# A change to a kernel

A Trainium2 kernel in raw Bass. Each change is traced through the code before it is run; then its result is given, and at the end why.

## The inputs

From the reference program:

~~~python
kernel_name = 'mk_adaln_ffn_d2_seqx_r8_a4fa26'
~~~

The reference program's inputs, by name, type and shape:

~~~text
x: float32 [4, 256, 128]
cond_1024: float32 [4, 128]
L0_cond_w_q: float32 [128, 128]
L0_cond_b_q: float32 [128]
L0_cond_w_k: float32 [128, 128]
L0_cond_b_k: float32 [128]
L0_cond_w_v: float32 [128, 128]
L0_cond_b_v: float32 [128]
L0_cond_w_o: float32 [128, 128]
L0_cond_b_o: float32 [128]
L0_cond_w_f1: float32 [128, 512]
L0_cond_b_f1: float32 [512]
L0_cond_w_f2: float32 [512, 128]
L0_cond_b_f2: float32 [128]
L0_cond_w_ada: float32 [128, 768]
L0_cond_b_ada: float32 [768]
L0_ffn_gate_w: float32 [64, 128]
L0_ffn_gate_bias: float32 [64]
L0_ffn_We_gate: float32 [64, 128, 64]
L0_ffn_We_up: float32 [64, 128, 64]
L0_ffn_We_down: float32 [64, 64, 128]
L0_ffn_Ws_gate: float32 [128, 64]
L0_ffn_Ws_up: float32 [128, 64]
L0_ffn_Ws_down: float32 [64, 128]
L1_cond_base_up: float32 [128, 128]
L1_cond_base_down: float32 [128, 128]
L1_cond_ln_gamma: float32 [128]
L1_cond_ln_beta: float32 [128]
L1_cond_W1: float32 [128, 128]
L1_cond_bias1: float32 [128]
L1_cond_W2: float32 [128, 4096]
L1_cond_bias2: float32 [4096]
L1_ffn_w_gate: float32 [384, 128]
L1_ffn_w_up: float32 [384, 128]
L1_ffn_w_down: float32 [128, 384]
~~~

## The kernel

This version passes the check below. Parts that the changes do not touch are left out, as marked.

~~~python
import math
from contextlib import ExitStack
import numpy as np
import concourse.bass as bass
from concourse import mybir
F32 = mybir.dt.float32
F32R = mybir.dt.float32r
I32 = mybir.dt.int32
ALU = mybir.AluOpType
ACT = mybir.ActivationFunctionType
X = mybir.AxisListType.X
EPS = 1e-7
MAX_TANH = float(np.float32(1.0 - 1e-5))
A_MAX = math.atanh(MAX_TANH)
# ... lines 15 to 17 left out
RSQRT_GUESS = float(0x5F3759DF)
INV_SQRT_LEAD = 0.2740593615314377
# ... lines 20 to 25 left out
def program(nc, a, out, cw_dram):
    x_d = a["x"].rearrange("b s d -> (b s) d")
    B, S, D = a["x"].shape
    TOK = B * S
    P = 128
    NT = TOK // P
# ... lines 32 to 34 left out
    FF = a["L0_cond_w_f1"].shape[1]
    KF = FF // P
    NE = a["L0_ffn_gate_w"].shape[0]
    NG = 8
    EG = NE // NG
# ... lines 40 to 45 left out
    HALF = 512
    PAIRS = NE // 2
    RING = 4
    WS = 4
    LAG = 3
# ... lines 51 to 56 stand in the diff
            return ctx.enter_context(nc.sbuf_tensor(name, shape, dt))
        sems = {}
        def sem(name):
            if name not in sems:
                sems[name] = ctx.enter_context(nc.semaphore(name))
            return sems[name]
        PS = ctx.enter_context(nc.psum_tensor("PS", [P, 8, HALF], F32))
        ident = sb("ident", [P, P])
        ones = sb("ones", [P, P])
        magic = sb("magic", [P, 1])
        magic_neg = sb("magic_neg", [P, 1])
# ... lines 68 to 79 left out
        w_f1 = sb("w_f1", [P, FF])
        FW = sb("FW", [P, KF, 2 * D + 1])
        GF = sb("GF", [P, 3 * D + 2])
        b_f2 = sb("b_f2", [P, D])
        gate_w = sb("gate_w", [NE, D])
        gate_wT = sb("gate_wT", [P, NE])
        gate_b = sb("gate_b", [P, NE])
# ... lines 87 to 104 left out
        uT = sb("uT", [P, TOK])
        xT = sb("xT", [P, TOK])
        SQ = sb("SQ", [P, 3 * NT * D])
# ... lines 108 to 110 left out
        pexp = sb("pexp", [P, 4, 2 * HALF])
# ... lines 112 to 114 left out
        st = sb("st", [P, 64, NT])
# ... lines 116 to 118 left out
        nh = sb("nh", [P, 4, 3 * NT * NH + 3 * NT])
        ar, wv, x1, tmp = (pexp[:, i, :].rearrange("p (t d) -> p t d", t=NT) for i in range(4))
        w2 = BIG2[:, :]
        qs = BIG1[:, 0, :].rearrange("p (t h c d) -> p t h c d", t=NT, h=NH, c=4)
        ks = BIG1[:, 1, :].rearrange("p (t h c d) -> p t h c d", t=NT, h=NH, c=4)
        vs = BIG2[:, :].rearrange("p (t h c) -> p t h c", t=NT, h=NH)
        gram, fold1, bsq = GF[:, 0:D], GF[:, 2 * D + 1:3 * D + 1], GF[:, 3 * D + 1:3 * D + 2]
        fold0_g = GF[:, D:2 * D + 1]
        F2_BANKS = (4, 5, 0)
        def f2_of(t, c0=0, c1=D):
            return PS[:, F2_BANKS[t // 3], t % 3 * (D + 4) + c0:t % 3 * (D + 4) + c1]
        ringw = BIG1[:, 0, 0:RING * 3 * P].rearrange("p (s k n) -> p s k n", s=RING, k=3)
        ringc = BIG1[:, 1, :].rearrange("p (s n) -> p s n", s=RING)
        sil = SQ[:, 0:2 * HALF].rearrange("p (s n) -> p s n", s=2)
        tb = SQ[:, 2 * HALF:4 * HALF].rearrange("p (s n) -> p s n", s=2)
        hb = SQ[:, 4 * HALF:6 * HALF].rearrange("p (s n) -> p s n", s=2)
        hsplit = qkT[:, :, :, :, :].rearrange("p a b g n -> p (a b g n)")\
            .rearrange("p (s c n) -> p s c n", s=4, c=2)
        hTs = sb("hTs", [P, 2, TOK], F32R)
# ... lines 138 to 145 stand in the diff
        c_cond = sb("c_cond", [B, D])
        csq = sb("csq", [B, D])
        cst = sb("cst", [B, 16])
        cT = sb("cT", [P, B])
        hcT = sb("hcT", [P, B])
        nhf = nh[:, :, :].rearrange("p a n -> p (a n)")
        low = nhf[:, 0:HALF].rearrange("p (k b r) -> p k b r", k=4, b=B)
        lowT = nhf[:, HALF:2 * HALF].rearrange("p (k n) -> p k n", k=4)
        oaf = o_acc[:, :, :, :].rearrange("p t h c -> p (t h c)")
        down_e = oaf[:, 0:HALF].rearrange("p (b n) -> p b n", b=B)
        up_e = oaf[:, HALF:2 * HALF].rearrange("p (b n) -> p b n", b=B)
# ... lines 157 to 161 left out
        gateI, upI, g2I, sgI = (v.bitcast(I32) for v in (gateF, upF, g2F, sgF))
        midT = ar[:, :, :].rearrange("p t d -> p (t d)")
# ... lines 164 to 166 left out
        res = ar
        table_scratch = sb("table_scratch", [P, 1])
# ... lines 169 to 183 left out
        HT = 4
        W = HT * NH
        def qk_parts(n, k):
            tiles = slice(HT * n, HT * n + HT)
# ... lines 188 to 191 left out
        def head_values(n, k):
            hr = 3 * (W + HT)
            f = nh[:, 1, n * hr + k * W:n * hr + (k + 1) * W].unsqueeze(2).to_broadcast([P, W, HD])
            return qkv[:, k, HT * n:HT * n + HT, :].rearrange("p t (h d) -> p (t h) d", d=HD), f
        def v_rows(n):
            return vs[:, HT * n:HT * n + HT, :, 0:HD].rearrange("p t h d -> p (t h) d")
# ... lines 198 to 208 left out
        def pair_mix(sp, j, e0):
            for k in range(2):
                sp.dma_start(ringc[64 * k:64 * k + 64, j, :],
                             cw_dram[bass.ds(e0 + k, 1), :].to_broadcast([64, TOK]))\
                    .then_inc(sem(f"mix_loaded{j}"), 16)
        @block.sync
        def _(sp):
# ... lines 216 to 253 left out
            sp.wait_ge(sem("cwT_ready"), 4)
            sp.dma_start(cw_dram[0:2 * RING, :], cwT[0:2 * RING, :]).then_inc(sem("cw_first"), 16)
            sp.dma_start(cw_dram[2 * RING:NE, :], cwT[2 * RING:NE, :]).then_inc(sem("cw_stored"), 16)
# ... lines 257 to 260 left out
            with sp.Fori(0, PAIRS // RING - 1) as it:
                for j in range(RING):
                    sp.wait_ge(sem("w_split"), RING * it + j + 1)
                    pair_weights(sp, j, 2 * (RING * (it + 1) + j))
                    sp.wait_ge(sem("h_done"), 2 * (RING * it + j + 1))
# ... lines 266 to 272 left out
        def _(pool):
            G = nc.gpsimd
            G.memset(ident[:, :], 0.0).then_inc(sem("pool_a"), 1)
            G.memset(ones[:, :], 1.0).then_inc(sem("ones_ready"), 1)
            G.memset(magic[:, :], ROUND).then_inc(sem("ones_ready"), 1)
            G.memset(magic_neg[:, :], -ROUND).then_inc(sem("ones_ready"), 1)
# ... lines 279 to 311 left out
            pool.wait_ge(sem("ar_ready"), NT)
            G.memset(low, 0.0).then_inc(sem("low_zero"), 1)
            def split_low(p, j):
                pool.wait_ge(sem("w_high"), p + 1)
                G.tensor_tensor(wsplit[:, j, :, 1, :], ringw[:, j, :, :], wsplit[:, j, :, 0, :].bitcast(F32),
                                ALU.subtract).then_inc(sem("w_split"), 1)
# ... lines 318 to 331 left out
        def _(pe):
# ... lines 333 to 341 left out
            T.transpose(PS[:, 5, 0:B], cond[:, :], ident[0:B, 0:B]).then_inc(sem("condT_mm"), 1)
# ... lines 343 to 354 left out
            T.transpose(PS[:, 5, P:P + NE], gate_w[:, :], ident[0:NE, 0:NE]).then_inc(sem("bup_mm"), 1)
# ... lines 356 to 380 left out
            def qk_transposes(n):
                t, src = n // 2, (qs, ks)[n % 2]
                pe.wait_ge(sem(("qks_ready", "qks_second")[t // HT]), n % 2 + 1)
# ... lines 384 to 428 left out
            T.transpose(PS[:, 1, 0:B], c_cond[:, :], ident[0:B, 0:B]).then_inc(sem("cT_mm"), 1)
# ... lines 430 to 462 left out
            def wo(n):
                pe.wait_ge(sem("ohT_ready"), n + 1)
                for t in range(HT * n, HT * n + HT):
                    m = T.matmul(PS[:, 2 + n, (t % 4) * P:(t % 4 + 1) * P], uT[:, t * P:(t + 1) * P], w_o[:, :],
# ... lines 467 to 471 left out
            for k in range(KF):
                m = T.transpose(PS[:, 4, k * P:(k + 1) * P], w_f1[:, k * P:(k + 1) * P], ident[:, :])
# ... lines 474 to 476 left out
            for i in range(9):
                m = T.transpose(PS[:, 5 + i // 4, (i % 4) * P:(i % 4 + 1) * P], q_w[:, i, :], ident[:, :])
            m.then_inc(sem("wqT_mm"), 1)
            def keep_clock(bank, count):
                for _ in range(count):
                    T.matmul(PS[:, bank, :], ident[:, :], w_f1[:, :], start=True, stop=True)
            keep_clock(3, 2)
# ... lines 484 to 494 left out
            pe.wait_ge(sem("ar_ready"), NT)
# ... lines 496 to 507 left out
            for n in range(2):
                pe.wait_ge(sem(("uT_ready", "uT_second")[n]), 4)
                T.matmul(PS[:, 2 + n, :], gram, uT[:, n * HALF:(n + 1) * HALF], start=True, stop=True)\
                    .then_inc(sem("y_mm"), 1)
            row_norms(1)
            for t in range(NT):
                if t % 4 == 0:
                    pe.wait_ge(sem("z_ready"), t // 4 + 1)
                m = T.matmul(PS[:, 7, t:t + 1], SQ[:, TOK + t * P:TOK + (t + 1) * P], ones[:, 0:1],
# ... lines 517 to 525 stand in the diff
            m.then_inc(sem("lowT_mm"), 1)
            pe.wait_ge(sem("lowT_ready"), 1)
            pe.wait_ge(sem("ar_ready"), NT + 1)
            for b in range(B):
                r0 = 32 * b
                T.matmul(PS[:, 4 + b, 0:P], lowT[r0:r0 + R, 2, :], lowT[r0:r0 + R, 3, :], start=True, stop=True)
# ... lines 532 to 537 stand in the diff
                if t % 4 == 0:
                    pe.wait_ge(sem("hT_ready"), t // 4 + 1)
                m = T.matmul(PS[:, 4, t * NE:(t + 1) * NE], hT[:, t * P:(t + 1) * P], gate_wT[:, :],
                             start=True, stop=True)
            m.then_inc(sem("route_mm"), 1)
            pe.wait_ge(sem("ld_sh"), 48)
            for par in range(2):
                tok = slice(par * HALF, (par + 1) * HALF)
                T.matmul(PS[0:64, par, :], ws_gate[:, :], hT[:, tok], start=True, stop=True).then_inc(sem("gate_mm"), 1)
                T.matmul(PS[0:64, 2 + par, :], ws_up[:, :], hT[:, tok], start=True, stop=True)\
# ... lines 548 to 554 left out
            def gate_up(q, par, j, first=False):
                x = hTs[:, :, par * HALF:(par + 1) * HALF]
                pe.wait_ge(sem("silu_done"), q - 1)
                three_pass(PS[:, par, :], wsplit[:, j, 0, :, :], x, P, True, True).then_inc(sem("gate_mm"), 1)
                pe.wait_ge(sem("t_done"), q - 1)
                three_pass(PS[:, 2 + par, :], wsplit[:, j, 1, :, :], x, P, True, True).then_inc(sem("up_mm"), 1)
            def down(q, slot, par, j, stop=False):
                pe.wait_ge(sem("lo_done"), q - 1)
                three_pass(PS[:, 4 + par, :], wsplit[:, j, 2, :, :], hsplit[:, slot, :, :], P, False, stop, True)\
                    .then_inc(sem("down_mm"), 1)
            UNITS = 2 * PAIRS
            STEP = 8
            pe.wait_ge(sem("hTs_low"), 2)
            pe.wait_ge(sem("w_split"), 1)
            for r in range(2):
                gate_up(r + 2, r, 0)
            for par in range(2):
# ... lines 572 to 581 stand in the diff
                    if turn > 0:
                        pe.wait_ge(sem("cwT_ready"), 2 * turn - 1 + n)
                    for t in range(HT):
                        c = slice(t * P, (t + 1) * P)
                        if experts is None:
                            m = T.transpose(PS[0:NE, 6 + n, c], tmp[:, HT * n + t, 0:NE], ident[:, :])
                        else:
                            for i, e in enumerate(experts):
                                m = T.matmul(PS[64 * i:64 * i + 64, 6 + n, c],
# ... lines 591 to 607 stand in the diff
                        pe.wait_ge(sem("w_split"), STEP // 2 * it + (k + LAG) // 2 + 1)
                    gate_up(STEP * it + k + LAG + 2, (k + LAG) % 2, (k + LAG) // 2 % WS)
                    down(STEP * it + k + 2, k % 4, k % 2, k // 2 % WS)
            for k in range(STEP):
                r = UNITS - STEP + k
                if k + LAG < STEP:
                    if (k + LAG) % 2 == 0:
                        pe.wait_ge(sem("w_split"), (r + LAG) // 2 + 1)
                    gate_up(r + LAG + 2, (k + LAG) % 2, (k + LAG) // 2 % WS)
                down(r + 2, k % 4, k % 2, k // 2 % WS, stop=(k >= STEP - 2))
# ... lines 618 to 632 left out
            for t in range(NT):
                m = T.transpose(PS[:, 4 + t // 4, (t % 4) * P:(t % 4 + 1) * P], x1T[:, t * P:(t + 1) * P], ident[:, :])
                if t % 4 == 3:
                    m.then_inc(sem("x1tok_mm"), 1)
            def spread_max(i):
                pe.wait_ge(sem("pmax_ready"), i + 1)
                T.transpose(PS[:, 7, (i % 4) * P:(i % 4 + 1) * P], gmx[:, i:i + 1].to_broadcast([P, P]), ident[:, :])\
                    .then_inc(sem("max_mm"), 1)
            def keep_clock(count):
                for _ in range(count):
                    T.matmul(PS[:, 6, :], ident[:, :], x1T[:, 0:HALF], start=True, stop=True)
            keep_clock(2)
            spread_max(0)
            keep_clock(2)
            for n in range(2 * MI):
# ... lines 648 to 651 left out
                T.matmul(PS[:, n, :], q_wT[:, 3 + n // 2, :], cq[:, n % 2 * HALF:(n % 2 + 1) * HALF],
                         start=True, stop=True).then_inc(sem("g_mm"), 1)
            for n in range(2 * MI):
                pe.wait_ge(sem("g_copied"), n // 2 + 1)
                T.matmul(PS[:, n, :], q_wT[:, n // 2, :], cq[:, n % 2 * HALF:(n % 2 + 1) * HALF],
# ... lines 657 to 673 left out
        def _(act):
            A = nc.scalar
            def copy_out(dst, bank, mm, value, done):
                act.wait_ge(sem(mm), value)
                A.activation(dst, PS[:, bank, :], ACT.Copy).then_inc(sem(done), 1)
            def tile_squares(src, region, row, done, ready):
                for t in range(NT):
                    act.wait_ge(sem(ready[0]), ready[1] + t)
                    A.activation(SQ[:, region * TOK + t * D:region * TOK + (t + 1) * D], src[:, t, :], ACT.Square,
                                 accum_out=st[:, row, t:t + 1]).then_inc(sem(done), 1)
# ... lines 684 to 686 left out
            A.activation(condT[:, :], PS[:, 5, 0:B], ACT.Copy).then_inc(sem("condT_ready"), 1)
            def norm_logs(k):
                act.wait_ge(sem("clipped_ready"), k + 1)
                A.activation(st[:, 8, :], st[:, 7, :], ACT.Ln, bias=ones[:, 0:1]).then_inc(sem("ln_ready"), 1)
                A.activation(st[:, 9, :], st[:, 7, :], ACT.Ln, bias=ones[:, 0:1], scale=-1.0)\
                    .then_inc(sem("ln_ready"), 1)
            def modulated(k):
# ... lines 694 to 699 left out
                A.activation(SQ[:, 0:HALF], uT[:, 0:HALF], ACT.Square).then_inc(sem("squ_ready"), 1)
# ... lines 701 to 707 left out
            A.activation(base_upT[:, :], PS[:, 5, 0:P], ACT.Copy).then_inc(sem("bup_ready"), 1)
            A.activation(gate_wT[:, :], PS[:, 5, P:P + NE], ACT.Copy).then_inc(sem("bup_ready"), 1)
# ... lines 710 to 716 left out
            A.activation(cT[:, :], PS[:, 1, 0:B], ACT.Copy).then_inc(sem("cT_ready"), 1)
            for k in range(2):
                act.wait_ge(sem("qk_scaled"), k + 1)
                v, hi, lo = qk_parts(0, k)
                A.activation(hi.bitcast(F32R), v, ACT.Copy).then_inc(sem("qk_high"), 1)
            def second_high(k):
                act.wait_ge(sem("second_scaled"), k + 1)
                v, hi, lo = qk_parts(1, k)
                A.activation(hi.bitcast(F32R), v, ACT.Copy).then_inc(sem("second_high"), 1)
            for n in range(2):
                act.wait_ge(sem("gates_mm"), n + 1)
                A.activation(gates[:, 2 * n:2 * n + 2, :, :].rearrange("p b g n -> p (b g n)"), PS[:, 6 + n, :],
                             ACT.Copy).then_inc(sem("gates_ready"), 1)
            act.wait_ge(sem("hc_mm"), 1)
            A.activation(hcT[:, :], PS[:, 1, 16:16 + B], ACT.Gelu, bias=bias1[:, 0:1]).then_inc(sem("hcT_ready"), 1)
            def head_squares(n):
                act.wait_ge(sem("on_ready"), n + 1)
                A.activation(SQ[:, n * HALF:(n + 1) * HALF],
                             ohs[:, n * W:(n + 1) * W, :].rearrange("p n d -> p (n d)"), ACT.Square)\
                    .then_inc(sem("sqo_ready"), 1)
            for n in range(B * NH // 2):
# ... lines 738 to 740 left out
                A.activation(pexp[:, n % 4, :], PS[:, 2 * (n % 2):2 * (n % 2) + 2, :].rearrange("p a n -> p (a n)"),
# ... lines 742 to 746 left out
            def row_sums(k, n):
                for t in range(HT * n, HT * n + HT):
                    act.wait_ge(sem("ar_ready"), NT * k + t + 1)
                    A.activation(SQ[:, t * D:(t + 1) * D], ar[:, t, :], ACT.Square, accum_out=st[:, 18, t:t + 1])\
                        .then_inc(sem("sqar_ready"), 1)
            def gated_sums(k, n):
                act.wait_ge(sem("wv_ready"), 2 * k + n + 1)
                for t in range(HT * n, HT * n + HT):
                    A.activation(SQ[:, TOK + t * D:TOK + (t + 1) * D], wv[:, t, :], ACT.Square,
                                 accum_out=st[:, 19, t:t + 1]).then_inc(sem("sqwv_ready"), 1)
            def angles(k):
                act.wait_ge(sem("na_ready"), k + 1)
                A.activation(st[:, 24, :], st[:, 23, :], ACT.Tanh).then_inc(sem("tanh_ready"), 1)
            def scaled(k):
                act.wait_ge(sem("gyro_ready"), 2 * k + 1)
                for t in range(SCALED, NT):
                    A.activation(tmp[:, t, :], (xt, x1)[k][:, t, :], ACT.Copy, scale=st[:, 27, t:t + 1])\
                        .then_inc(sem("scaled_second"), 1)
            copy_out(uT[:, 0:HALF], 0, "ohT_mm", 1, "ohT_ready")
            head_squares(1)
            act.wait_ge(sem("foldT_mm"), 1)
            A.activation(FW[:, :, 0:D], PS[:, 4, :].rearrange("p (k n) -> p k n", k=KF), ACT.Copy)\
                .then_inc(sem("foldT_ready"), 1)
            A.activation(table_scratch[:, :], magic_neg[:, :], ACT.Tanh)
            row_sums(0, 0)
            copy_out(uT[:, HALF:TOK], 1, "ohT_mm", 2, "ohT_ready")
# ... lines 773 to 775 left out
            angles(0)
            act.wait_ge(sem("wqT_mm"), 1)
            A.activation(q_wT[:, :, :].rearrange("p k n -> p (k n)"),
                         PS[:, 5:8, :].rearrange("p a n -> p (a n)")[:, 0:9 * P], ACT.Copy)\
                .then_inc(sem("wqT_ready"), 1)
            act.wait_ge(sem("fold_mm"), 1)
            A.activation(GF[:, :], PS[:, 0, 0:3 * D + 2], ACT.Copy).then_inc(sem("fold_ready"), 1)
            scaled(0)
            norm_logs(1)
            modulated(1)
# ... lines 786 to 806 stand in the diff
            act.wait_ge(sem("route_mm"), 1)
            A.activation(RT[:, 0:NT * NE], PS[:, 4, :], ACT.Sigmoid).then_inc(sem("logits_read"), 1)
# ... lines 809 to 819 stand in the diff
                act.wait_ge(sem("cwT_mm"), mm)
                A.activation(dst[:, n * HALF:(n + 1) * HALF], PS[0:parts, 6 + n, :], ACT.Copy)\
                    .then_inc(sem("cwT_ready"), 1)
            UNITS = 2 * PAIRS
            STEP = 8
# ... lines 825 to 856 stand in the diff
            high(UNITS - 1, 1, 3)
            for n in range(2):
                act.wait_ge(sem("mid_mm"), n + 1)
                A.activation(midT[:, n * HALF:(n + 1) * HALF], PS[:, n, :], ACT.Gelu).then_inc(sem("mid_ready"), 1)
            for n in range(2):
                act.wait_ge(sem("x1tok_mm"), n + 1)
                A.activation(flat(x1tok)[:, n * HALF:(n + 1) * HALF], PS[:, 4 + n, :], ACT.Copy)\
# ... lines 864 to 867 left out
            rounded(cq[:, HALF:TOK], cF[:, HALF:TOK], 0).then_inc(sem("rounded"), 1)
            for m in range(MI - 1):
                act.wait_ge(sem("g_max"), m + 1)
                A.activation(gateF[:, m, :], up_banks(m), ACT.Copy).then_inc(sem("g_copied"), 1)
            A.activation(table_scratch[:, :], magic[:, :], ACT.Sigmoid)
            def whole(dst, src, i):
                return A.activation(dst, src, ACT.Copy, scale=qsc[:, i, 1:2])
# ... lines 875 to 877 left out
            for m in range(2):
# ... lines 879 to 882 left out
                A.activation(sgF[:, m, :], gateI[:, m, :], ACT.Sigmoid, scale=qsc[:, 1, 2:3]).then_inc(sem("rounded"), 1)
                act.wait_ge(sem("rounded"), 3 + 2 * m)
                A.activation(sgI[:, m, :], sgF[:, m, :], ACT.Copy, scale=65536.0).then_inc(sem("sig_ready"), 1)
            act.wait_ge(sem("g_copied"), MI)
            A.activation(sgF[:, 2, :], gateI[:, 2, :], ACT.Sigmoid, scale=qsc[:, 1, 2:3]).then_inc(sem("rounded"), 1)
            act.wait_ge(sem("rounded"), 6)
            A.activation(sgI[:, 2, :], sgF[:, 2, :], ACT.Copy, scale=65536.0).then_inc(sem("sig_ready"), 1)
            act.wait_ge(sem("qsc_ready"), 3)
            def two_steps(dst, src, i, count):
                rounded(dst, src, i).then_inc(sem("rounded"), 1)
                act.wait_ge(sem("rounded"), count)
                A.activation(dst, dst, ACT.Identity, bias=magic_neg[:, 0:1]).then_inc(sem("rounded"), 1)
# ... lines 895 to 904 left out
        def _(dve):
            V = nc.vector
            steps = [0]
            def step(ins):
                steps[0] += 1
                ins.then_inc(sem("dve_step"), 1)
                dve.wait_ge(sem("dve_step"), steps[0])
            def go(ins):
                steps[0] += 1
                ins.then_inc(sem("dve_step"), 1)
            def settle():
                dve.wait_ge(sem("dve_step"), steps[0])
            def tell(ins, name, value):
                ins.then_inc(sem(name), 1)
# ... lines 919 to 924 left out
            def quartic(scale):
                lead = (INV_SQRT_LEAD * scale) ** 0.25
                return lead, [(lead * b, lead * lead * c) for b, c in INV_SQRT_QUADS]
            def rsqrt_square(y, s, t, scale, read=None):
                step(V.scalar_tensor_tensor(t, y, quartic(scale)[0], y, ALU.mult, ALU.mult))
                ins = V.tensor_tensor(t, t, s, ALU.mult)
# ... lines 931 to 938 left out
            def rsqrt_finish(y, t, w, scale):
                (b0, c0), (b1, c1) = quartic(scale)[1]
                dve.wait_ge(sem("dve_step"), steps[0] - 1)
# ... lines 942 to 949 left out
            def clamp_factor(r, n2, t, read=None):
                rsqrt(r, n2, t, A_MAX, read)
                step(V.tensor_scalar(r, r, 1.0, None, ALU.min))
# ... lines 953 to 959 left out
            def hyper_norm(k, src):
# ... lines 961 to 966 left out
                first = steps[0] - NT
                for t in range(NT):
                    dve.wait_ge(sem("dve_step"), first + t + 1)
# ... lines 970 to 1052 left out
            def head_norms(n):
                dve.wait_ge(sem("sqh_ready"), HT * (n + 1))
# ... lines 1055 to 1103 left out
            def head_outputs(n, part):
                h = slice(n * W, (n + 1) * W)
                tiles = slice(HT * n, HT * n + HT)
                rs, n2, fh, sc = (nh[:, i, h] for i in range(4))
# ... lines 1108 to 1140 left out
            def first_clamp(part):
                r, n2, t, w = (st[:, i, 0:HT] for i in (14, 15, 16, 45))
# ... lines 1143 to 1166 left out
            def half(n):
                return slice(HT * n, HT * n + HT)
            def projected_rows(n):
                dve.wait_ge(sem("ld_o"), 32)
                dve.wait_ge(sem("wo_mm"), n + 1)
                for t in range(HT * n, HT * n + HT):
                    V.scalar_tensor_tensor(ar[:, t, :], PS[:, 2 + n, (t % 4) * P:(t % 4 + 1) * P],
                                           st[:, 14, t:t + 1], b_o[:, :], ALU.mult, ALU.add).then_inc(sem("ar_ready"), 1)
            def gated_rows(k, n):
                dve.wait_ge(sem("ar_ready"), NT * k + HT * (n + 1))
                V.tensor_tensor(wv[:, half(n), :].rearrange("p (b i) d -> p b i d", b=2),
                                ar[:, half(n), :].rearrange("p (b i) d -> p b i d", b=2),
                                gates[:, 2 * n:2 * n + 2, k, :].unsqueeze(2).to_broadcast([P, 2, TB, D]),
                                ALU.mult).then_inc(sem("wv_ready"), 1)
# ... lines 1181 to 1186 left out
            gated_rows(0, 0)
            projected_rows(1)
            gated_rows(0, 1)
            def gyro(k, src, dst):
                s = st
                go(V.tensor_scalar(s[:, 28, :], s[:, 3, :], -float(D), 1.0, ALU.mult, ALU.add))
                for t in range(NT):
                    if t % HT == 0:
                        dve.wait_ge(sem("wv_ready"), 2 * k + t // HT + 1)
                    go(V.scalar_tensor_tensor(SQ[:, 2 * TOK + t * D:2 * TOK + (t + 1) * D], src[:, t, :], 1.0,
# ... lines 1197 to 1199 left out
                settle()
                rsqrt(s[:, 20:22, :], s[:, 18:20, :], s[:, 32:34, :])
                go(V.tensor_tensor(s[:, 23, :], s[:, 19, :], s[:, 21, :], ALU.mult))
                step(V.tensor_scalar(s[:, 22, :], s[:, 20, :], A_MAX, 1.0, ALU.mult, ALU.min))
# ... lines 1204 to 1209 left out
                go(V.tensor_tensor(s[:, 26, :], s[:, 24, :], s[:, 24, :], ALU.mult))
                go(V.tensor_tensor(s[:, 25, :], s[:, 25, :], s[:, 24, :], ALU.mult))
# ... lines 1212 to 1214 left out
                go(V.tensor_scalar(s[:, 29, :], s[:, 29, :], 1.0, EPS, ALU.add, ALU.max))
                go(V.scalar_tensor_tensor(s[:, 27, :], s[:, 25, :], 2.0, s[:, 26, :], ALU.mult, ALU.add))
                go(V.tensor_tensor(s[:, 28, :], s[:, 28, :], s[:, 22, :], ALU.mult))
                settle()
# ... lines 1219 to 1222 left out
                for t in range(SCALED):
                    go(V.tensor_scalar(tmp[:, t, :], src[:, t, :], s[:, 27, t:t + 1], None, ALU.mult))
                settle()
# ... lines 1226 to 1233 left out
            for n in range(2):
                h = slice(n * HALF, (n + 1) * HALF)
                dve.wait_ge(sem("y_mm"), n + 1)
                V.tensor_tensor(SQ[:, TOK + n * HALF:TOK + (n + 1) * HALF], PS[:, 2 + n, :], uT[:, h], ALU.mult)\
                    .then_inc(sem("z_ready"), 1)
            norm_clamp(1)
# ... lines 1240 to 1261 stand in the diff
                dve.wait_ge(sem("hTs_high"), n + 1)
                V.tensor_tensor(hTs[:, 1, h], hT[:, h], hTs[:, 0, h].bitcast(F32), ALU.subtract)\
                    .then_inc(sem("hTs_low"), 1)
            def product(q, par, m, dst, done):
                dve.wait_ge(sem("up_mm"), q + 1)
                dve.wait_ge(sem("silu_done"), q + 1)
                V.tensor_tensor(dst, sil[0:m, par, :], PS[0:m, 2 + par, :], ALU.mult).then_inc(sem(done), 1)
            def shared_product(q):
# ... lines 1270 to 1279 stand in the diff
            prob = RT[:, 0:NTE]
            biased = RT[:, NTE:2 * NTE]
            step(V.tensor_tensor(biased.rearrange("p (t e) -> p t e", t=NT), prob.rearrange("p (t e) -> p t e", t=NT),
                                 gate_b[:, :].unsqueeze(1).to_broadcast([P, NT, NE]), ALU.add))
            G8 = NT * NG
            grp = biased.rearrange("p (g e) -> p g e", e=EG)
            a1 = RT[:, 2 * NTE:2 * NTE + G8 * 4].rearrange("p (g e) -> p g e", e=4)
            b1 = RT[:, 3 * NTE:3 * NTE + G8 * 4].rearrange("p (g e) -> p g e", e=4)
            go(V.tensor_tensor(a1, grp[:, :, 0:4], grp[:, :, 4:8], ALU.max))
            step(V.tensor_tensor(b1, grp[:, :, 0:4], grp[:, :, 4:8], ALU.min))
            for w in (2, 1):
                t1 = RT[:, 4 * NTE:4 * NTE + G8 * w].rearrange("p (g e) -> p g e", e=w)
                go(V.tensor_tensor(t1, a1[:, :, 0:w], a1[:, :, w:2 * w], ALU.min))
                go(V.tensor_tensor(b1[:, :, 0:w], b1[:, :, 0:w], b1[:, :, w:2 * w], ALU.max))
                step(V.tensor_tensor(a1[:, :, 0:w], a1[:, :, 0:w], a1[:, :, w:2 * w], ALU.max))
                step(V.tensor_tensor(b1[:, :, 0:w], b1[:, :, 0:w], t1, ALU.max))
# ... lines 1296 to 1301 left out
            step(V.tensor_tensor(gs[:, :, 0:NG], a1[:, :, 0].rearrange("p (t g) -> p t g", t=NT),
                                 b1[:, :, 0].rearrange("p (t g) -> p t g", t=NT), ALU.add))
            for t in range(NT):
                go(V.max(m8[:, t, :], gs[:, t, 0:NG]))
            settle()
            step(V.memset(m8[:, :, TOPG:8], -BIG))
            shared_product(1)
            for t in range(NT):
                go(V.match_replace(gr[:, t, :], m8[:, t, :], gs[:, t, :], 2 * BIG))
            settle()
            step(V.tensor_scalar(gr, gr, 2 * BIG, -BIG, ALU.not_equal, ALU.mult))
# ... lines 1313 to 1326 stand in the diff
            step(V.tensor_reduce(st[:, 30, :], rest, X, ALU.add))
            step(V.tensor_scalar(st[:, 30, :], st[:, 30, :], 1e-20, None, ALU.add))
            step(V.reciprocal(st[:, 31, :], st[:, 30, :]))
# ... lines 1330 to 1364 stand in the diff
            def absmax(dst, src):
                return V.tensor_reduce(dst, src, X, ALU.max, apply_absolute_value=True)
            NUQ = 2 + 2 * PAIRS
            for n in range(2):
                dve.wait_ge(sem("down_mm"), NUQ - 1 + n)
                h = slice(n * HALF, (n + 1) * HALF)
                tell(V.tensor_tensor(x1T[:, h], xT[:, h], PS[:, 4 + n, :], ALU.add), "x1T_ready", n + 1)
            for n in range(2):
                dve.wait_ge(sem("ad_mm"), n + 1)
                h = slice(n * HALF, (n + 1) * HALF)
# ... lines 1375 to 1396 left out
            round_own(cq[:, 0:HALF], cF[:, 0:HALF], 0)
            integers(cq[:, 0:HALF], cq[:, 0:HALF]).then_inc(sem("cq_ready"), 1)
            dve.wait_ge(sem("rounded"), 1)
            integers(cq[:, HALF:TOK], cq[:, HALF:TOK]).then_inc(sem("cq_ready"), 1)
# ... lines 1401 to 1470 left out
~~~

## The check

Each version is built for the chip and then run in the instruction-level simulator with its race detector on. The run must end, and the outputs must be finite and agree with the reference within bounds. A version can fail by a data race, a semaphore race, a deadlock, NaN or inf, wrong values, a read of memory that it has not written, or a refusal by the build. The simulator fills memory that was never written with NaN and refuses most reads of bytes that still belong to an earlier tile.

## Change 1, to the kernel above

~~~diff
--- before.py
+++ after.py
@@ -51,6 +51,8 @@
     SCALED = 2
     SPREAD = 2
     AHEAD = 2
+    EARLY = 5
+    HOMES = 6
     ctx = ExitStack()
     with ctx:
         def sb(name, shape, dt=F32):
@@ -138,8 +140,10 @@
         wsplit = sb("wsplit", [P, WS, 3, 2, P], F32R)
         hmoe = u
         hT = uT
-        def mixed_home(par, first):
-            return hb[:, par, :] if first else PS[:, 6 + par, :]
+        def unit_home(r, par):
+            if isinstance(r, int) and r < HOMES:
+                return pexp[:, r // 2, par * HALF:(par + 1) * HALF]
+            return PS[:, 6 + par, :]
         cwT = gates[0:NE, :, :, :].rearrange("p b g n -> p (b g n)")
         ohs = qkv[:, 0, :, :].rearrange("p t (h d) -> p (t h) d", d=HD)
         RT = qkv[:, :, :, :].rearrange("p a t d -> p (a t d)")
@@ -517,9 +521,8 @@
                              start=True, stop=True)
             m.then_inc(sem("sums_mm"), 1)
             for t in range(NT):
-                m = T.matmul(f2_of(t, 0, D + 1), uT[:, t * P:(t + 1) * P], fold0_g, start=True, stop=True)
-                if t in (2, 5, 7):
-                    m.then_inc(sem("f2_mm"), 1)
+                T.matmul(f2_of(t, 0, D + 1), uT[:, t * P:(t + 1) * P], fold0_g, start=True, stop=True)\
+                    .then_inc(sem("f2_mm"), 1)
             for k in range(4):
                 m = T.transpose(PS[:, 6, k * P:(k + 1) * P], low[:, k, :, :].rearrange("p b r -> p (b r)"),
                                 ident[:, :])
@@ -532,6 +535,8 @@
                 m = T.matmul(PS[:, 4 + b, P:2 * P], lowT[r0:r0 + R, 1, :], lowT[r0:r0 + R, 0, :],
                              start=True, stop=True)
             m.then_inc(sem("eff_mm"), 1)
+            pe.wait_ge(sem("wv_ready"), 4)
+            keep_clock(3, 6)
             for n in range(2):
                 transposed(hmoe, "sum1_ready", n, "hT_mm", 4)
             for t in range(NT):
@@ -572,10 +577,13 @@
                 pe.wait_ge(sem("shared_done"), par + 1)
                 T.matmul(PS[:, 4 + par, :], ws_down[:, :], hb[0:64, par, :], start=True, stop=False,
                          skip_group_check=True).then_inc(sem("down_mm"), 1)
-            for r in range(2, LAG):
-                if r % 2 == 0:
-                    pe.wait_ge(sem("w_split"), r // 2 + 1)
+            def first_gate_up(r):
+                pe.wait_ge(sem("w_split"), r // 2 + 1)
                 gate_up(r + 2, r % 2, r // 2 % WS)
+            def first_down(r):
+                down(r + 2, r % 4, r % 2, r // 2 % WS)
+            for r in range(2, EARLY):
+                first_gate_up(r)
             def mixing(turn, experts):
                 for n in range(2):
                     pe.wait_ge(sem("cw_ready"), 1)
@@ -591,17 +599,19 @@
                                              tmp[:, HT * n + t, e:e + 1].to_broadcast([P, 64]), ident[:, :],
                                              start=True, stop=True)
                     m.then_inc(sem("cwT_mm"), 1)
-            for _ in range(4):
-                T.matmul(PS[:, 7, :], ident[:, :], w_f1[:, :], start=True, stop=True)
+            T.matmul(PS[:, 7, :], ident[:, :], w_f1[:, :], start=True, stop=True)
             mixing(0, (0, 1))
             mixing(1, None)
-            for k in range(STEP):
-                if (k + LAG) % 2 == 0:
-                    pe.wait_ge(sem("w_split"), (k + LAG) // 2 + 1)
-                gate_up(k + LAG + 2, (k + LAG) % 2, (k + LAG) // 2 % WS)
-                down(k + 2, k % 4, k % 2, k // 2 % WS)
-                if k == 0:
-                    mixing(2, (2, 3))
+            first_gate_up(5)
+            first_down(0)
+            mixing(2, (2, 3))
+            first_down(1)
+            first_gate_up(6)
+            first_down(2)
+            first_down(3)
+            for r in range(4, STEP):
+                first_gate_up(r + LAG)
+                first_down(r)
             with pe.Fori(1, UNITS // STEP - 1) as it:
                 for k in range(STEP):
                     if (k + LAG) % 2 == 0:
@@ -786,21 +796,23 @@
             act.wait_ge(sem("lowT_mm"), 1)
             A.activation(lowT[:, :, :].rearrange("p k n -> p (k n)"), PS[:, 6, :], ACT.Copy)\
                 .then_inc(sem("lowT_ready"), 1)
-            A.activation(table_scratch[:, :], magic_neg[:, :], ACT.Tanh)
+            A.activation(table_scratch[:, :], magic_neg[:, :], ACT.Sigmoid)
             for n in range(2):
                 row_sums(1, n)
                 gated_sums(1, n)
-            angles(1)
-            scaled(1)
-            for j in range(AHEAD):
+            def first_high(j):
                 act.wait_ge(sem(f"w_loaded{j}"), 48)
                 A.activation(wsplit[:, j, :, 0, :], ringw[:, j, :, :], ACT.Copy).then_inc(sem("w_high"), 1)
             act.wait_ge(sem("eff_mm"), 1)
             for i, eff in enumerate((down_e, up_e)):
                 A.activation(eff[:, :, :], PS[:, 4:8, i * P:(i + 1) * P], ACT.Copy).then_inc(sem("eff_copied"), 1)
+            first_high(0)
+            angles(1)
+            for j in range(1, RING):
+                first_high(j)
+            scaled(1)
             for n in range(2):
                 copy_out(hT[:, n * HALF:(n + 1) * HALF], n, "hT_mm", n + 1, "hT_ready")
-            for n in range(2):
                 act.wait_ge(sem("hT_ready"), n + 1)
                 A.activation(hTs[:, 0, n * HALF:(n + 1) * HALF], hT[:, n * HALF:(n + 1) * HALF], ACT.Copy)\
                     .then_inc(sem("hTs_high"), 1)
@@ -809,11 +821,11 @@
             def silu(q, par, m):
                 act.wait_ge(sem("gate_mm"), q + 1)
                 A.activation(sil[0:m, par, :], PS[0:m, par, :], ACT.Silu).then_inc(sem("silu_done"), 1)
-            def high(r, par, slot, wait_slot=True, first=False):
+            def high(r, par, slot, wait_slot=True):
                 act.wait_ge(sem("h_done"), r + 1)
                 if wait_slot:
                     act.wait_ge(sem("down_mm"), r - 1)
-                A.activation(hsplit[:, slot, 0, :], mixed_home(par, first), ACT.Copy).then_inc(sem("hi_done"), 1)
+                A.activation(hsplit[:, slot, 0, :], unit_home(r, par), ACT.Copy).then_inc(sem("hi_done"), 1)
             silu(0, 0, 64)
             silu(1, 1, 64)
             def mixing_copy(n, mm, dst, parts):
@@ -825,32 +837,39 @@
             def silu_routed(r, par):
                 act.wait_ge(sem("t_done"), r + 1)
                 silu(r + 2, par, P)
-            def split_high(p, nj, turn, wait_slot=True):
+            def split_high(p, nj, turn):
                 act.wait_ge(sem(f"w_loaded{nj}"), 48 * turn)
-                if wait_slot:
-                    act.wait_ge(sem("down_mm"), 2 * p)
+                act.wait_ge(sem("down_mm"), 2 * p)
                 A.activation(wsplit[:, nj, :, 0, :], ringw[:, nj, :, :], ACT.Copy).then_inc(sem("w_high"), 1)
-            def expert_units(it, first=False, last=False):
+            def expert_units(it, last=False):
                 for k in range(STEP):
                     j = k // 2
-                    if first and k == 2:
-                        silu_routed(2, 0)
-                        for n in range(2):
-                            mixing_copy(n, 1 + n, ringc[:, 0, :], P)
-                        high(0, 0, 0, wait_slot=False, first=True)
-                        for n in range(2):
-                            mixing_copy(n, 3 + n, cwT, NE)
-                        high(1, 1, 1, wait_slot=False, first=True)
-                        for n in range(2):
-                            mixing_copy(n, 5 + n, ringc[:, 1, :], P)
-                    else:
-                        silu_routed(STEP * it + k, k % 2)
-                    if not (first and k < 3):
-                        high(STEP * it + k - 1, (k - 1) % 2, (k - 1) % 4, wait_slot=not (first and k < 5))
+                    silu_routed(STEP * it + k, k % 2)
+                    high(STEP * it + k - 1, (k - 1) % 2, (k - 1) % 4)
                     if k % 2 == 1 and not (last and j >= RING - AHEAD):
-                        split_high(RING * it + j, (j + AHEAD) % RING, it + 1 + (j + AHEAD) // RING,
-                                   wait_slot=not (first and j < 2))
-            expert_units(0, first=True)
+                        split_high(RING * it + j, (j + AHEAD) % RING, it + 1 + (j + AHEAD) // RING)
+            def first_high_part(r):
+                high(r, r % 2, r % 4, wait_slot=r >= 4)
+            for r in range(EARLY):
+                silu_routed(r, r % 2)
+            for n in range(2):
+                mixing_copy(n, 1 + n, ringc[:, 0, :], P)
+            for r in range(2):
+                first_high_part(r)
+            for n in range(2):
+                mixing_copy(n, 3 + n, cwT, NE)
+            silu_routed(5, 1)
+            for n in range(2):
+                mixing_copy(n, 5 + n, ringc[:, 1, :], P)
+            first_high_part(2)
+            first_high_part(3)
+            silu_routed(6, 0)
+            split_high(2, 0, 2)
+            first_high_part(4)
+            silu_routed(7, 1)
+            first_high_part(5)
+            split_high(3, 1, 2)
+            first_high_part(6)
             with act.Fori(1, UNITS // STEP - 1) as it:
                 expert_units(it)
             expert_units(UNITS // STEP - 1, last=True)
@@ -1240,22 +1259,63 @@
             f1s = st[:, 44, :]
             dve.wait_ge(sem("sums_mm"), 1)
             step(V.tensor_tensor(f1s, PS[:, 7, 0:NT], st[:, 14, :], ALU.mult))
-            for t0, t1 in ((0, 3), (3, 6), (6, 8)):
-                dve.wait_ge(sem("f2_mm"), t0 // 3 + 1)
-                v = PS[:, F2_BANKS[t0 // 3], 0:3 * (D + 4)].rearrange("p (t n) -> p t n", n=D + 4)[:, 0:t1 - t0, D]
+            def f1_linear(t0, t1):
+                dve.wait_ge(sem("f2_mm"), t1)
+                c = t0 % 3
+                v = PS[:, F2_BANKS[t0 // 3], 0:3 * (D + 4)].rearrange("p (t n) -> p t n", n=D + 4)[:, c:c + t1 - t0, D]
                 go(V.scalar_tensor_tensor(f1s[:, t0:t1], v, 2.0, f1s[:, t0:t1], ALU.mult, ALU.add))
-                for t in range(t0, t1):
-                    go(V.scalar_tensor_tensor(ar[:, t, :], f2_of(t), st[:, 14, t:t + 1], fold1, ALU.mult, ALU.add))
+            def f2_row(t):
+                dve.wait_ge(sem("f2_mm"), t + 1)
+                go(V.scalar_tensor_tensor(ar[:, t, :], f2_of(t), st[:, 14, t:t + 1], fold1, ALU.mult, ALU.add))
+            def f2_clamped(t):
+                V.scalar_tensor_tensor(ar[:, t, :], ar[:, t, :], st[:, 46, t:t + 1], b_f2[:, :], ALU.mult, ALU.add)\
+                    .then_inc(sem("ar_ready"), 1)
+            def f1_factor(n, between):
+                h = half(n)
+                n2, y, t, w = st[:, 40, h], st[:, 46, h], st[:, 47, h], st[:, 48, h]
+                lead, ((b0, c0), (b1, c1)) = quartic(A_MAX)
+                def link(i, ins):
+                    go(ins)
+                    made = steps[0]
+                    between(i)
+                    dve.wait_ge(sem("dve_step"), made)
+                link(0, V.tensor_tensor(f1s[:, h], f1s[:, h], st[:, 14, h], ALU.mult))
+                link(1, V.tensor_scalar(n2, f1s[:, h], bsq, 0.0, ALU.add, ALU.max))
+                link(2, V.tensor_scalar(y.bitcast(I32), n2.bitcast(I32), -0.5, RSQRT_GUESS, ALU.mult, ALU.add))
+                link(3, V.scalar_tensor_tensor(t, y, lead, y, ALU.mult, ALU.mult))
+                link(4, V.tensor_tensor(t, t, n2, ALU.mult))
+                go(V.scalar_tensor_tensor(w, t, b0, t, ALU.add, ALU.mult))
+                link(5, V.scalar_tensor_tensor(t, t, b1, t, ALU.add, ALU.mult))
+                link(6, V.scalar_tensor_tensor(y, w, c0, y, ALU.add, ALU.mult))
+                link(7, V.scalar_tensor_tensor(y, t, c1, y, ALU.add, ALU.mult))
+                link(8, V.tensor_scalar(y, y, 1.0, None, ALU.min))
+            def rows_meanwhile(i):
+                if i < 2:
+                    f2_row(i + 2)
+                elif i in (4, 6):
+                    f2_row(2 + i // 2)
+                elif i == 8:
+                    f2_row(6)
+            def clamped_meanwhile(i):
+                if i < HT:
+                    f2_clamped(i)
+                elif i == 6:
+                    gated_rows(1, 0)
+            f1_linear(0, 3)
+            for t in range(2):
+                f2_row(t)
+            f1_linear(3, 4)
             settle()
-            step(V.tensor_tensor(f1s, f1s, st[:, 14, :], ALU.mult))
-            step(V.tensor_scalar(st[:, 40, :], f1s, bsq, 0.0, ALU.add, ALU.max))
-            clamp_factor(st[:, 14, :], st[:, 40, :], st[:, 16, :])
+            f1_factor(0, rows_meanwhile)
+            f2_row(7)
+            f1_linear(4, 6)
+            f1_linear(6, 8)
             dve.wait_ge(sem("ld_f2"), 48)
-            for t in range(NT):
-                V.scalar_tensor_tensor(ar[:, t, :], ar[:, t, :], st[:, 14, t:t + 1], b_f2[:, :], ALU.mult, ALU.add)\
-                    .then_inc(sem("ar_ready"), 1)
-                if t % HT == HT - 1:
-                    gated_rows(1, t // HT)
+            settle()
+            f1_factor(1, clamped_meanwhile)
+            for t in range(HT, NT):
+                f2_clamped(t)
+            gated_rows(1, 1)
             gyro(1, x1, hmoe)
             for n in range(2):
                 h = slice(n * HALF, (n + 1) * HALF)
@@ -1270,10 +1330,10 @@
                 product(q, q, 64, hb[0:64, q, :], "shared_done")
                 dve.wait_ge(sem("shared_done"), q + 1)
                 V.memset(st[:, 42, :], 0.0).then_inc(sem("t_done"), 1)
-            def product_routed(r, par, first=False, wait_slot=True):
+            def product_routed(r, par, wait_slot=True):
                 if wait_slot:
                     dve.wait_ge(sem("lo_done"), r - 1)
-                product(r + 2, par, P, tb[:, par, :] if first else PS[:, 6 + par, :], "t_done")
+                product(r + 2, par, P, unit_home(r, par), "t_done")
             dve.wait_ge(sem("logits_read"), 1)
             dve.wait_ge(sem("ld_gb"), 16)
             NTE = NT * NE
@@ -1313,14 +1373,16 @@
             step(V.tensor_tensor(biased.rearrange("p (t g e) -> p t g e", t=NT, g=NG),
                                  biased.rearrange("p (t g e) -> p t g e", t=NT, g=NG),
                                  gr[:, :, 0:NG].unsqueeze(3).to_broadcast([P, NT, NG, EG]), ALU.add))
-            product_routed(0, 0, first=True, wait_slot=False)
+            product_routed(0, 0, wait_slot=False)
             cand = biased.rearrange("p (t e) -> p t e", t=NT)
             rest = RT[:, 2 * NTE:3 * NTE].rearrange("p (t e) -> p t e", t=NT)
             for t in range(NT):
                 go(V.max(m8[:, t, :], cand[:, t, :]))
+            product_routed(1, 1, wait_slot=False)
             settle()
             for t in range(NT):
                 go(V.match_replace(rest[:, t, :], m8[:, t, :], cand[:, t, :], 2 * BIG))
+            product_routed(2, 0, wait_slot=False)
             settle()
             step(V.scalar_tensor_tensor(rest, rest, 2 * BIG, prob.rearrange("p (t e) -> p t e", t=NT),
                                         ALU.is_equal, ALU.mult))
@@ -1330,35 +1392,52 @@
             step(V.tensor_scalar(st[:, 31, :], st[:, 31, :], ROUTE_SCALE, None, ALU.mult))
             V.tensor_tensor(tmp[:, :, 0:NE], rest, over_d(st[:, 31, :], NT, NE), ALU.mult)\
                 .then_inc(sem("cw_ready"), 1)
-            def low_part(r, par, slot, first=False):
+            def low_part(r, par, slot):
                 dve.wait_ge(sem("hi_done"), r + 1)
-                V.tensor_tensor(hsplit[:, slot, 1, :], mixed_home(par, first), hsplit[:, slot, 0, :].bitcast(F32),
+                V.tensor_tensor(hsplit[:, slot, 1, :], unit_home(r, par), hsplit[:, slot, 0, :].bitcast(F32),
                                 ALU.subtract).then_inc(sem("lo_done"), 1)
-            def mixed(r, par, j, first=False):
+            def mixed(r, par, j):
                 dve.wait_ge(sem("t_done"), r + 3)
-                V.tensor_tensor(mixed_home(par, first), tb[:, par, :] if first else PS[:, 6 + par, :],
+                V.tensor_tensor(unit_home(r, par), unit_home(r, par),
                                 ringc[:, j, par * HALF:(par + 1) * HALF], ALU.mult).then_inc(sem("h_done"), 1)
             UNITS = 2 * PAIRS
             STEP = 8
-            def expert_units(it, peeled=False):
+            def expert_units(it):
                 for k in range(STEP):
                     j, r = k // 2, STEP * it + k
-                    if peeled and k == 2:
-                        dve.wait_ge(sem("cwT_ready"), 5)
-                    if peeled and k == 3:
-                        dve.wait_ge(sem("cwT_ready"), 6)
-                    if not (peeled and k < 2):
-                        product_routed(r, k % 2, wait_slot=not (peeled and k < 4))
-                    if not (peeled and k < 1):
-                        low_part(r - 1, (k - 1) % 2, (k - 1) % 4, first=peeled and k <= 2)
-                    if peeled and k < 2:
-                        dve.wait_ge(sem("cwT_ready"), 1 + k)
-                    if not (peeled and j < SPREAD):
-                        dve.wait_ge(sem(f"mix_loaded{j}"), 32 * (it if j < SPREAD else it + 1))
-                    mixed(r, k % 2, j, first=peeled and k < 2)
-            product_routed(1, 1, first=True, wait_slot=False)
-            dve.wait_ge(sem("down_mm"), 2)
-            expert_units(0, peeled=True)
+                    product_routed(r, k % 2)
+                    low_part(r - 1, (k - 1) % 2, (k - 1) % 4)
+                    dve.wait_ge(sem(f"mix_loaded{j}"), 32 * (it if j < SPREAD else it + 1))
+                    mixed(r, k % 2, j)
+            def first_mixed(r):
+                j = r // 2
+                if j < SPREAD:
+                    dve.wait_ge(sem("cwT_ready"), (1, 2, 5, 6)[r])
+                else:
+                    dve.wait_ge(sem(f"mix_loaded{j}"), 32)
+                mixed(r, r % 2, j)
+            def first_low(r):
+                low_part(r, r % 2, r % 4)
+            product_routed(3, 1, wait_slot=False)
+            first_mixed(0)
+            first_mixed(1)
+            first_low(0)
+            first_low(1)
+            product_routed(4, 0, wait_slot=False)
+            product_routed(5, 1, wait_slot=False)
+            first_mixed(2)
+            first_mixed(3)
+            first_low(2)
+            first_low(3)
+            first_mixed(4)
+            product_routed(6, 0)
+            first_low(4)
+            first_mixed(5)
+            product_routed(7, 1)
+            first_low(5)
+            first_mixed(6)
+            first_low(6)
+            first_mixed(7)
             with dve.Fori(1, UNITS // STEP) as it:
                 expert_units(it)
             low_part(UNITS - 1, 1, 3)
~~~

### Trace

Step 1. The hunks, in diff order.
- Constants: `EARLY = 5`, `HOMES = 6`.
- `mixed_home` becomes `unit_home`: int units 0 to 5 live in `pexp[:, r // 2, ...]`, later units in PSUM bank 6 or 7.
- PE: `f2_mm` rises once per row (banks 4, 5, 0).
- PE: `keep_clock(3, 6)` after `wv_ready` 4 (bank 3).
- PE: gate/up of units 2 to 4 go ahead of the mixing; the first 8 units are hand-ordered.
- ACT: Sigmoid warm-up; `first_high` for four slots (`w_loaded`, `wsplit`, `w_high`), with `angles(1)` and `scaled(1)` moved; the hT copy and its high part are fused per half.
- ACT: `high`/`split_high` signatures change and the first units are hand-ordered.
- DVE: FFN row factor split in halves (`st` rows 40, 44, 46, 47, 48).
- DVE: `product_routed`, `low_part` and `mixed` use `unit_home`; the products of units 1 and 2 move into routing; units 3 to 7 are hand-ordered.

Step 2. Do the `pexp` homes collide? Planes 0, 1, 2 are `ar`, `wv`, `x1`; plane 3 is `tmp`, which holds the mixing weights and is not used by `r < 6`. The ACT square readers of `ar` and `wv`, and `gyro` and `scaled(1)` on `x1`, all feed hmoe before hT exists, and every product needs a matmul on hT. `x1T` is formed from `xT`, not `x1`. In the Fori body `r` is not an int, so it takes PSUM. Unit 7 is in bank 7 on both sides of the loop entry. The homes agree.

Step 3. Does `keep_clock(3, 6)` overwrite a live bank 3? DVE last reads it as `PS[:, 2 + n, :]` with n = 1, followed by `z_ready`, and PE waited for `z_ready` 2 in the sums loop. The next writer is PE's own shared up matmul. `wv_ready` reaches 2 + 2 = 4. At this call the two-argument `keep_clock` is still the bound one. Closed.

Step 4. The per-row `f2_mm`. `f1_linear(3, 4)` waits for `f2_mm` 4 and reads bank 5, column D of row 3. PE issues rows 4 and 5 into the same bank with no wait on DVE. `f2_row(4)` (against row 5) and `f2_row(6)` (against row 7, bank 0) have the same form. The Trainium skill's PSUM page says two engines in one bank and quadrant at the same time collide even on disjoint columns, so ordering is by bank. The old signals after rows 2, 5, 7 closed each bank. Overlap here depends on how far PE is ahead of DVE. This is a possible bank conflict and stays open as a second finding.

Step 5. Half factors. The first half takes `st[:, 44, 0:4]` after `f1_linear(0,3)`, `(3,4)` and `settle()`. Each link waits for its own count before the next link reads. `w` is issued with `go` just before link 5. Link 5 rewrites `t`, which `w` reads, and then waits for a count that includes both. In the second half, `f2_clamped(0..3)` needs `st[46, 0:4]`, row values and `ld_f2`, all behind `settle()`. `gated_rows(1, 0)` at i = 6 waits for `ar_ready` 12, given by `f2_clamped(0..3)` at i = 0 to 3. `f2_row(t)` for 0 to 7 appears once each: 0, 1, then 2, 3 (i = 0, 1), 4 (i = 4), 5 (i = 6), 6 (i = 8), then 7. Complete.

Step 6. ACT prelude. `first_high(0)` to `first_high(3)` each wait for `w_loaded{j}` 48 and fill fresh `wsplit` slots. The order of `w_high` remains 0, 1, 2, 3, 4. The initial loads and the later Pool loop are left out, so nothing is concluded from them. `low` and `lowT` are not touched by this.

Step 7. PE start. Unit 4 has q = 6: `silu_done` 5 and `t_done` 5, which is two shared plus products 0, 1, 2. DVE issues these before `cw_ready`, so the mixing is reachable. ACT's `silu_routed(4)` needs `t_done` 5 and `gate_mm` 7, also reachable.

Step 8. Mixing. PE runs mixing 0 (`cwT_mm` 1, 2), then mixing 1 waits for `cwT_ready` 1, 2. ACT copies twice, and DVE has `product_routed(3)` (`up_mm` 6, `silu_done` 6), then `mixed` 0 and 1. ACT's `high` 0 and 1 give `hi_done` 2, and DVE's `low` 0 and 1 give `lo_done` 2. PE's `first_gate_up(5)` needs `t_done` 6, which is product 3: met. `first_down(0)` needs `lo_done` 1: met. ACT copies to `cwT_ready` 4, and PE's mixing 2 waits for 3, 4: met.

Step 9. DVE continues with `product_routed(4, 0, wait_slot=False)` and `(5, ...)`, taking `t_done` to 8. `first_mixed(2)` and `(3)` wait for `cwT_ready` 5, 6: met. ACT's highs 2 and 3 follow, and `first_low(2)`, `(3)` raise `lo_done` to 4. `first_mixed(4)` needs `mix_loaded2` 32 and `t_done` 7.

Step 10. Next in DVE order is `product_routed(6, 0)`. Its default is `wait_slot=True`, so it runs `dve.wait_ge(sem("lo_done"), r - 1)`, which is `lo_done` >= 5. Who has raised `lo_done`? The printed incrementer is `low_part`, once per unit, and units 0, 1, 2, 3 give 4. The fifth is `first_low(4)`, which stands directly after `product_routed(6, 0)` on the same engine.

Step 11. Could a shared unit add one? `shared_product` raises `shared_done` and, by its memset, `t_done`; it never touches `lo_done`. The PE side agrees: `down(r + 2, ...)` waits for `lo_done` `q - 1` = r + 1, so the count equals the number of units. The loop body is consistent too: before product r it has done lows 0 to r - 2, exactly r - 1. For r = 6 that would be lows 0 to 4, but the new order delays low 4. The old peeled code at r = 4 asked for 3 and had lows 0, 1, 2. The new order is therefore one short.

Step 12. Can another engine release it? DVE's wait blocks its own stream, and no other engine runs `low_part`. ACT can do `high(4)` (`h_done` 5, `down_mm` 3) and then stops at `silu_routed(7)`, which needs `t_done` 8 (met) and `gate_mm` 10. PE reaches gate 7 (q = 9, `t_done` 8: met), then `first_down(4)` waits for `lo_done` 5 as well. All stop. `product_routed(7, 1)` asks for 6 with 5 lows done, the same fault again.

Step 13. Remaining waits: `split_high(2, 0, 2)` needs `down_mm` 4 (downs 0 and 1), and `split_high(3, 1, 2)` needs 6. Both are sound. `high(r)` from r = 4 needs `down_mm` r - 1, the right slot reuse.

Step 14. Ranking. The DVE wait for `lo_done` 5 with only 4 possible holds on every schedule. The shared-bank reads of step 4 come earlier in the program but depend on overlap and on how the detector treats disjoint columns. The forecast is a hang at `product_routed(6, 0)`.

Verdict before the run: it deadlocks (chance of passing: 4 in 100).

### Result

The version failed with a data race.

~~~text
PsumBankConflict: PSUM bank conflict (core 0): DVE READ(PS) and the earlier PE WRITE(PS) both use PSUM bank 5, partitions 0-31, and nothing orders them: the earlier instruction is PE instruction #516 and engine DVE is only synchronized with PE instructions through #514.
Prior Instruction I-1035 :  PE Matmult out=[dt.float32@PS_set+2824:[[4096, 128], [1, 129]]] in=[dt.float32@GF_set+128:[[386, 128], [1, 129]], dt.float32@uT_set+640:[[1024, 128], [1, 128]]] start_tensor_calc=True stop_tensor_calc=True tile_size=(128, 128) tile_position=(0, 0)  update:S[f2_mm]++1
Current Instruction I-2784 : DVE TensorScalarPtr wait:S[f2_mm]>=4 out=[dt.float32@st_set+355:[[512, 128], [1, 1]]] in=[dt.float32@PS_set+2688:[[4096, 128], [132, 1]], 2, dt.float32@st_set+355:[[512, 128], [1, 1]]] op0=AluOpType.mult reverse0=False op1=AluOpType.add reverse1=False apply_transpose=False is_tensor_scalar_addr=False is_scalar_tensor_tensor=True is_tensor_tensor_scan=False negate_second_output=False  update:S[dve_step]++1
  Fil
~~~

## Trying a fix

Step 4 found it: the read at PS_set+2688 after `f2_mm` 4 is `f1_linear(3, 4)`; the write at PS_set+2824, PE #516, is row 5. Both use bank 5, so waits need bank totals 3, 6, 8. Steps 10 and 12 give the hidden `lo_done` hang.

~~~diff
--- before.py
+++ after.py
@@ -1261,10 +1261,10 @@
             step(V.tensor_tensor(f1s, PS[:, 7, 0:NT], st[:, 14, :], ALU.mult))
             def f1_linear(t0, t1):
-                dve.wait_ge(sem("f2_mm"), t1)
+                dve.wait_ge(sem("f2_mm"), min(t0 // 3 * 3 + 3, NT))
                 c = t0 % 3
                 v = PS[:, F2_BANKS[t0 // 3], 0:3 * (D + 4)].rearrange("p (t n) -> p t n", n=D + 4)[:, c:c + t1 - t0, D]
                 go(V.scalar_tensor_tensor(f1s[:, t0:t1], v, 2.0, f1s[:, t0:t1], ALU.mult, ALU.add))
             def f2_row(t):
-                dve.wait_ge(sem("f2_mm"), t + 1)
+                dve.wait_ge(sem("f2_mm"), min(t // 3 * 3 + 3, NT))
                 go(V.scalar_tensor_tensor(ar[:, t, :], f2_of(t), st[:, 14, t:t + 1], fold1, ALU.mult, ALU.add))
             def f2_clamped(t):
@@ -1431,8 +1431,8 @@
             first_low(3)
             first_mixed(4)
-            product_routed(6, 0)
+            product_routed(6, 0, wait_slot=False)
             first_low(4)
             first_mixed(5)
-            product_routed(7, 1)
+            product_routed(7, 1, wait_slot=False)
             first_low(5)
             first_mixed(6)
~~~

Every f2 read now follows all rows of its bank, and PE needs nothing from DVE between those rows. Units 6 and 7 are the first in banks 6 and 7; units 4 and 5 live in `pexp`, so their low parts guard nothing there. The mixing copies do, and `cwT_ready` 5 and 6 were already awaited. With those waits gone, the printed counts run through to unit 7. The left-out SP loads and Pool loop remain the main risk. Chance of passing: 85 in 100.

The patched version passed the check.

The pass shows that waits for 3, 6 and 8 order every f2 read behind its bank's last row. With that conflict and the `lo_done` waits mended in one patch, the run ends; neither hunk was tested alone, and nothing was run on a chip. It cures the fault and gives up only the overlap of DVE reads with later rows of the same bank. The per-row signals stay, though only those totals are awaited.

## Why change 1 failed

The rule is that of the Trainium skill's PSUM page: guard PSUM by bank and quadrant, not by address. Before the change, `if t in (2, 5, 7)` raised `f2_mm` only behind a bank's last row, so a counted signal meant that PE had written every f2 row of that bank. On a chip, the page says, accesses that overlap raise error 1004 and colliding reads mostly return wrong data.

The trace in hindsight. Step 14 went wrong. Step 4 had found the exact pair and quoted the bank rule, and step 14 then demoted it as depending "on overlap and on how the detector treats disjoint columns". The same PSUM page settles disjoint columns, and the message reports missing order, which no timing supplies. This DVE read also stands well before `product_routed(6, 0)` in DVE's stream, so it is met first.

The count in steps 10 and 11 holds: `lo_done` >= 5 with four lows done. That hang was never run by itself; the patched version removes it with `wait_slot=False` on both products.

Step 12 misplaces ACT's stop. PE's `first_gate_up(7)` supplies `gate_mm` 10, so ACT passes `silu_routed(7)` and stops at `first_high_part(5)`, waiting for `h_done` 6.

To carry over. When a signal is moved from once per PSUM bank to once per row, check that PE has no later write into the same bank and quadrant that the reader's wait leaves unordered, even at disjoint columns. Such a pair met early in the reader's stream ranks before a certain hang further on.
